# A change to a kernel

A Trainium2 kernel in raw Bass. Each change is traced through the code before it is run; then its result is given, and at the end why.

## The inputs

The reference program's inputs, by name, type and shape:

~~~text
x: float32 [16, 128, 256]
ctx_512: float32 [16, 128, 64]
L0_attn_Wk: float32 [256, 256]
L0_attn_bk: float32 [256]
L0_attn_Wv: float32 [256, 256]
L0_attn_bv: float32 [256]
L0_attn_Wr: float32 [256, 256]
L0_attn_br: float32 [256]
L0_attn_Wo: float32 [256, 256]
L0_attn_bo: float32 [256]
L0_attn_tmk: float32 [1, 1, 256]
L0_attn_tmv: float32 [1, 1, 256]
L0_attn_tmr: float32 [1, 1, 256]
L0_attn_time_decay: float32 [256]
L0_attn_time_first: float32 [256]
L0_ffn_rn_pre1: float32 [256]
L0_ffn_rn_pre2: float32 [256]
L0_ffn_rn_post1: float32 [256]
L0_ffn_rn_post2: float32 [256]
L0_ffn_rn_post: float32 [256]
L0_ffn_w_gate: float32 [256, 1024]
L0_ffn_w_up: float32 [256, 1024]
L0_ffn_w_down: float32 [1024, 256]
L0_ffn_router_w: float32 [256, 8]
L0_ffn_router_scale: float32 [256]
L0_ffn_per_expert_scale: float32 [8]
L0_ffn_we_gate: float32 [8, 256, 128]
L0_ffn_we_up: float32 [8, 256, 128]
L0_ffn_we_down: float32 [8, 128, 256]
L1_attn_Wq: float32 [2048, 256]
L1_attn_Wk: float32 [512, 256]
L1_attn_Wv: float32 [512, 256]
L1_attn_Wo: float32 [256, 2048]
L1_attn_qn_w: float32 [128]
L1_attn_kn_w: float32 [128]
L1_xattn_Wq: float32 [256, 256]
L1_xattn_Wkv_expand: float32 [512, 64]
L1_xattn_Wout: float32 [256, 256]
L1_ffn_w_gate: float32 [1024, 256]
L1_ffn_w_up: float32 [1024, 256]
L1_ffn_w_down: float32 [256, 1024]
~~~

## The kernel

This version passes the check below. Parts that the changes do not touch are left out, as marked.

~~~python
from contextlib import ExitStack
import numpy as np
import concourse.bass as bass
from concourse import mybir
ALU = mybir.AluOpType
ACT = mybir.ActivationFunctionType
AX = mybir.AxisListType
F32 = mybir.dt.float32
BF16 = mybir.dt.bfloat16
F32R = mybir.dt.float32r
I32 = mybir.dt.int32
P = 128
NB = 16
# ... lines 14 to 22 left out
ROW = P + 1
# ... lines 24 to 31 left out
HEADS, KVH, DH = 16, 4, 128
# ... lines 33 to 38 left out
ROWS = {}
_at = 0
for _name, _n in (("L0_attn_bo", D), ("L0_ffn_rn_post1", D), ("L0_ffn_rn_post2", D),
                  ("L0_ffn_rn_post", D), ("L1_attn_qn_w", DH), ("L1_attn_kn_w", DH),
                  ("L0_ffn_per_expert_scale", EXPERTS)):
    ROWS[_name] = slice(_at, _at + _n)
    _at += _n
ROWS_N = _at
CONST = {}
_at = 0
for _name, _n in (("ident", P), ("cos", P), ("sin", P), ("window", P), ("causal", P),
                  ("odd", 1), ("half", 2), ("below", P), ("iota", P), ("row", 1), ("order", EXPERTS)):
    CONST[_name] = slice(_at, _at + _n)
    _at += _n
CONST_N = _at
# ... lines 54 to 58 left out
class Own:
    def __init__(self, engine, sem):
        self.engine, self.sem, self.n = engine, sem, 0
    def did(self, instruction):
        instruction.then_inc(self.sem, 1)
        self.n += 1
        return self.n
    def wait(self, n=None):
        self.engine.wait_ge(self.sem, self.n if n is None else n)
    def again(self):
        self.wait()
# ... lines 70 to 80 left out
def load(nc, net):
# ... lines 82 to 88 left out
    sp.dma_start(net.const[:], dram["const"]).then_inc(net.in_const, 16)
# ... lines 90 to 95 left out
    sp.dma_start(net.rows[:], dram["rows"]).then_inc(net.in_rows, 16)
# ... lines 97 to 99 left out
    for tile, source in ((net.gate0, dram["gate0"]), (net.up0, dram["up0"]), (net.down0, dram["down0"]),
                         (net.egu, dram["egu"]), (net.edown, dram["edown"])):
        sp.dma_start(tile[:], source).then_inc(net.in_ffn0, 16)
def split_keys(pool, own, net, t):
    odd = net.const[:, CONST["odd"]].broadcast_to([P, 2 * P])
    keys = (net.first_keys[:, t, :] if t < 4 else net.later_keys[:, t - 4, :]).bitcast(F32)
    key_parts = net.key_parts[:, t % 4, :]
    own.wait(own.did(pool.tensor_tensor(key_parts, keys, odd, ALU.mult)))
# ... lines 108 to 117 left out
def load_late(nc, net):
    for tile, source in ((net.xwq, net.dram["xwq"]), (net.xwkv, net.dram["xwkv"]), (net.xwout, net.dram["xwout"]),
                         (net.gate1, net.dram["gate1"]), (net.up1, net.dram["up1"]), (net.down1, net.dram["down1"])):
        nc.sync.dma_start(tile[:], source).then_inc(net.in_late, 16)
# ... lines 122 to 124 left out
def inverse_root(pool, own, out, value, scratch, scale, eps, half):
    own.wait(own.did(pool.tensor_scalar(scratch, value, scale, eps, ALU.mult, ALU.add)))
    return pool.tensor_tensor(out, scratch, half, ALU.pow)
def scale_of(pool, own, net, scratch, aggregated, ready, first, end, widen=1.0):
    of = slice(first, end)
    pool.wait_ge(aggregated, end)
    inverse_root(pool, own, net.rstd[:, of], net.mean_var[:, of, 1], scratch[:, of], widen, widen * LN_EPS,
                 net.half[:, of]).then_inc(ready, 1)
def layer_norm_scale(pool, own, net, scratch, aggregated, ready, head):
    for first, end in ((0, head), (head, NB)):
        scale_of(pool, own, net, scratch, aggregated, ready, first, end)
def rwkv(nc, net, sem):
    with ExitStack() as ctx:
        def sb(name, shape, dt=F32):
            return ctx.enter_context(nc.sbuf_tensor(name, shape, dt))
# ... lines 140 to 152 left out
        scratch, shift = sb("rw_scratch", [P, NB]), sb("rw_shift", [P, NB])
# ... lines 154 to 185 left out
        def tokens(tile, back=0, c=None):
            rows = tile[:, 0:KC * GB * ROW].rearrange("p (g w) -> p g w", w=ROW)[:, :, 1 - back:ROW - back]
            return rows if c is None else rows[:, GB * c:GB * c + GB, :]
        def chunk(tile, c, at=0):
            return tile[:, CHUNK * c + at:CHUNK * c + at + CHUNK]
        def before(name, c=None):
# ... lines 192 to 194 left out
        def by_row(tile, c=None):
            rows = tile[:].rearrange("p c (j t) -> p (c j) t", t=P)
            return rows if c is None else rows[:, GB * c:GB * c + GB, :]
# ... lines 198 to 204 left out
        def _(pool):
# ... lines 206 to 210 left out
            own.did(pool.memset(net.half[:], -0.5))
            own.wait(own.n)
            scale_of(pool, own, net, scratch, aggregated, rstd_ready, 0, GB)
            pool.memset(net.ones[:], 1.0).then_inc(preset, 1)
            for first, end in ((GB, 2 * GB), (2 * GB, NB)):
                scale_of(pool, own, net, scratch, aggregated, rstd_ready, first, end)
# ... lines 217 to 224 left out
            scale_of(pool, own, net, scratch, first_aggregated, first_rstd, 0, GB, float(HD))
        @block.tensor
        def _(pe):
# ... lines 228 to 235 left out
            def project(g, m):
                first = isinstance(g, int) and g == 0
                for oc in range(KC):
# ... lines 239 to 241 left out
                    for step, (w, h) in enumerate(((w_high, h_high), (w_low, h_high), (w_high, h_low))):
# ... lines 243 to 252 left out
            def bias(g):
# ... lines 254 to 258 left out
                bo = net.rows[0:1, ROWS["L0_attn_bo"]].unsqueeze(1).broadcast_to([1, 2, D])
# ... lines 260 to 271 left out
            ident = net.const[:, CONST["ident"]]
            pe.wait_ge(net.in_const, 16)
            pe.wait_ge(preset, 8)
            def one(g, first, last):
# ... lines 276 to 278 left out
                if first:
                    pe.wait_ge(net.in_rwkv[3], 16)
                    pe.wait_ge(net.in_rows, 16)
# ... lines 282 to 295 left out
        def _(act):
            own = Own(act, own_act)
            def round_w(m):
                act.wait_ge(net.in_rwkv[m], 16)
                for now in range(2):
                    for c in range(KC):
                        factor = col(TMK + 2 * m, c) if now else keep[:, KC * m + c:KC * m + c + 1]
                        act.activation(w_high[:, m, now, c, :], net.rwkv_w[:, m, c, :], ACT.Copy,
                                       scale=factor).then_inc(w_rounded, 1)
# ... lines 305 to 328 left out
            def weigh(g):
# ... lines 330 to 335 left out
                own.wait(own.n - KC)
                act.activation(tokens(e2), tokens(e2), ACT.Exp, scale=-1.0).then_inc(weight, 1)
                own.wait()
# ... lines 339 to 375 left out
        def _(dve):
            own = Own(dve, own_dve)
            def scan(g):
# ... lines 379 to 382 left out
                for c in range(KC):
                    own.wait(own.n - KC + 1 + c)
# ... lines 385 to 396 left out
            def divide(g):
                dve.wait_ge(er_read, g + 1)
                for i in range(2):
                    own.did(dve.reciprocal(by_pair(den, i), by_pair(den, i)))
                    own.wait()
# ... lines 402 to 404 left out
            def accumulate(g):
# ... lines 406 to 413 left out
                own.wait(own.n - 1)
                own.did(dve.tensor_tensor(by_row(den), before("bb"), by_row(rho), ALU.add))
                own.wait(own.n - 1)
                dve.tensor_tensor(tokens(e2v), by_row(rho), tokens(v), ALU.mult).then_inc(v_read, 1)
                own.wait()
# ... lines 419 to 423 left out
                own.wait()
# ... lines 425 to 435 left out
            def measure_first():
                own.wait()
# ... lines 438 to 440 left out
            def statistics(g):
# ... lines 442 to 444 left out
                own.wait()
# ... lines 446 to 451 left out
            def split_w(m):
                dve.wait_ge(net.in_rwkv[m], 16)
                for now in range(2):
                    for c in range(KC):
                        factor = col(TMK + 2 * m, c) if now else keep[:, KC * m + c:KC * m + c + 1]
                        dve.wait_ge(w_rounded, 2 * KC * m + KC * now + c + 1)
                        dve.scalar_tensor_tensor(w_low[:, m, now, c, :], net.rwkv_w[:, m, c, :], factor,
# ... lines 459 to 483 left out
            own.wait()
# ... lines 485 to 509 left out
        self.units, self.lag, self.at = units, lag, at
# ... lines 511 to 518 left out
        return self.unit(t if isinstance(t, int) else s + 2, u) % 2
    def head_bank(self, t, s):
        return self.head(t if isinstance(t, int) else s + 2) % 2
def pairs(engine, one, steps=NB):
    for s in range(2):
        one(s, s, s == 0, False)
    with engine.Fori(1, steps // 2 - 1) as p:
        for s in range(2):
            one(2 * p + s, s, False, False)
    for s in range(2):
        one(steps - 2 + s, s, False, s == 1)
def earlier(t, s, u, n, units):
    return (t, s, u - n) if u >= n else (t - 1, 1 - s, u - n + units)
def gqa(nc, net, sem):
    VW, HALVES, LEAD = 32, 2 * NB, 3
    FOLD = 4
    SLOTS, KEYS = 6, 4
    WIDEN = float(HD)
    PARTS = 4
    TR, O = 6, 7
    with ExitStack() as ctx:
        def sb(name, shape, dt=F32):
            return ctx.enter_context(nc.sbuf_tensor(name, shape, dt))
        h_tok = sb("gq_h_tok", [P, 2, D])
        h_parts = sb("gq_h_parts", [P, 2, KV_HEADS * 4, PARTS, HD], F32R)
        h_t = sb("gq_h_t", [P, SLOTS, BANK], F32R)
        kbd = net.kbd
        values = sb("gq_values", [P, 2, KV_HEADS, VW])
        least = sb("gq_least", [P, 2, 2, 4, 4])
        least_parts = sb("gq_least_parts", [P, 2, 4, P], F32R)
        least_t = sb("gq_least_t", [P, 2, BANK], F32R)
        chosen, minus = sb("gq_chosen", [P, 2]), sb("gq_minus", [P, 2, P], F32R)
        weights_t = sb("gq_weights_t", [P, 8, BANK])
# ... lines 552 to 557 stand in the diff
        keys_in, keys_split, keys_set = net.keys_in, net.keys_split, net.keys_set
        h_split = sem("gq_h_split")
        tables_set = sem("gq_tables_set")
        ones_set, chosen_set = sem("gq_ones_set"), sem("gq_chosen_set")
        values_in = sem("gq_values_in")
        normed = sem("gq_normed")
        h_turned, h_taken = sem("gq_h_turned"), sem("gq_h_taken")
        scored = sem("gq_scored")
        topped = sem("gq_topped")
        least_high, least_split = sem("gq_least_high"), sem("gq_least_split")
        least_turned, least_taken = sem("gq_least_turned"), sem("gq_least_taken")
        shifted = sem("gq_shifted")
        weighed = sem("gq_weighed")
        attended = sem("gq_attended")
        out_taken = sem("gq_out_taken")
        out_turned = sem("gq_out_turned")
        inverted = sem("gq_inverted")
        out_read = sem("gq_out_read")
        added = sem("gq_added")
        own_pool = sem("gq_own_pool")
        aggregated_ffn, rstd_ffn = sem("gq_aggregated_ffn"), sem("gq_rstd_ffn")
        block = ctx.enter_context(nc.Block("gqa"))
        def out_bank(n):
            return {HALVES - 3: 0, HALVES - 2: 1}.get(n, O)
        def set_by(t):
            return 64 * (t // 2) + 64
        @block.sync
        def _(sp):
            for t in range(2, NB):
                sp.wait_ge(keys_split, t + 1)
                sp.wait_ge(keys_set[t % 2], set_by(t - 2))
                if t >= KEYS:
                    sp.wait_ge(shifted, 8 * (t - KEYS) + 8)
# ... lines 591 to 594 left out
        def _(pool):
# ... lines 596 to 600 left out
            def split_h(t):
# ... lines 602 to 606 left out
                own.wait(own.did(pool.tensor_tensor(h_parts[:, s, :, 0:2, :], h, ones, ALU.mult)))
                pool.tensor_tensor(h_parts[:, s, :, 2:4, :], h, h_parts[:, s, :, 0:2, :].bitcast(F32),
                                   ALU.subtract).then_inc(h_split, 1)
            def fetch_values(t):
                if t >= 2:
                    pool.wait_ge(attended, 2 * t - 2)
                pool.tensor_copy(values[:, t % 2, :, 0:HD],
                                 net.ctx[:, t, :].rearrange("p (h d) -> p h d", d=HD)).then_inc(values_in, 1)
            def add(t):
                pool.wait_ge(out_read, 2 * t + 2)
                pool.tensor_tensor(net.x[:, t, :], net.x[:, t, :], out.rearrange("p c g j d -> p (c g j d)"),
                                   ALU.add).then_inc(added, 1)
            for t in range(3):
                split_h(t)
            pool.wait_ge(aggregated, NB - GB)
            inverse_root(pool, own, net.rstd[:, GB:NB], net.mean_var[:, GB:NB, 1], scratch[:, GB:NB], WIDEN,
                         WIDEN * LN_EPS, net.half[:, GB:NB]).then_inc(rstd_ready, 1)
            pool.memset(values[:], 0.0).then_inc(ones_set, 1)
            pool.wait_ge(ones_set, 1)
            pool.memset(values[:, :, :, HD:HD + 1], 1.0).then_inc(ones_set, 1)
            pool.wait_ge(ones_set, 2)
            pool.wait_ge(net.in_ctx, 16)
            fetch_values(0)
            for t in range(NB):
                if t >= 2:
                    add(t - 2)
                if t + 3 < NB:
                    split_h(t + 3)
                if t + 1 < NB:
                    fetch_values(t + 1)
                if t == 0:
                    pool.wait_ge(net.keys_in[2], 16)
                if t + KEYS < NB:
# ... lines 640 to 645 stand in the diff
            add(NB - 2)
            add(NB - 1)
        @block.tensor
        def _(pe):
            ident = net.const[:, CONST["ident"]]
            def turn_head(n):
                pe.wait_ge(h_split, n // 2 + 1)
                if n % 2 and n >= 3:
                    pe.wait_ge(least_taken, (n - 3) // 2 + 1)
                need(pe, h_taken, n)
                for j in range(4):
                    at = KV_HEADS * j + 4 * (n % 2)
                    mm = pe.transpose(ps[:, TR, j * P:j * P + P],
                                      h_parts[:, n // 2 % 2, at:at + 4].bitcast(F32), ident)
                mm.then_inc(h_turned, 1)
            def scores(n, j):
                if j == 0:
                    pe.wait_ge(h_taken, n + 1)
                    pe.wait_ge(keys_set[n // 2 % 2], set_by(n // 2))
                need(pe, topped, 4 * n + j - 1)
                pe.matmul(ps[:, j % 2, :], h_t[:, n % SLOTS, j * P:j * P + P], kbd[n // 2 % KEYS][:, n % 2, :, :],
                          start=True, stop=True).then_inc(scored, 1)
            def turn_least(t):
                pe.wait_ge(least_split, t + 1)
                pe.wait_ge(h_taken, min(2 * t + 3, HALVES))
                for j in range(4):
                    mm = pe.transpose(ps[:, TR, j * P:j * P + P], least_parts[:, t % 2, j].bitcast(F32), ident)
                mm.then_inc(least_turned, 1)
            def shifted_scores(n):
                pe.wait_ge(least_taken, n // 2 + 1)
                pe.wait_ge(tables_set, 2)
                for v in range(4):
                    g = 32 * v
                    need(pe, weighed, 4 * (n - 1) + v + 1)
# ... lines 680 to 759 left out
        def _(dve):
# ... lines 761 to 788 left out
                need(dve, added, n // 2)
                dve.tensor_tensor(out[:, n % 2], heads(n)[:, :, :, 0:HD], wide(rsum[:, n % 2], [P, 4, 4, HD]),
                                  ALU.mult).then_inc(out_read, 1)
            def measure(t):
                dve.wait_ge(added, t + 1)
                dve.bn_stats(net.stats[:, t, :], net.x[:, t, :])
            for t in range(3):
                normalise(t)
            dve.tensor_reduce(chosen[:], net.const[:, CONST["ident"]].rearrange("p (v c e) -> p c v e", v=4, e=2)[:, 0:2],
                              AX.XY, ALU.add).then_inc(chosen_set, 1)
            for b in range(GB, NB):
                dve.bn_aggr(net.mean_var[:, b, :], net.stats[:, b, :]).then_inc(aggregated, 1)
            for n in range(-LEAD, HALVES + 1):
                if n >= 2:
                    divide(n - 2)
                for j in range(4):
                    if n + LEAD < HALVES:
                        minimum(n + LEAD, j)
                    if j == 1 and n >= 0 and n % 2 == 0 and n // 2 + 3 < NB:
                        if n == 2:
                            dve.wait_ge(rstd_ready, 1)
                        normalise(n // 2 + 3)
                    if j == 2 and n >= 5 and n % 2 and n // 2 < NB:
                        measure(n // 2 - 2)
                if n % 2 == 0 and n + LEAD < HALVES:
                    split_least((n + LEAD) // 2)
                if n == HALVES - 3:
                    for b in range(NB - GB):
                        dve.bn_aggr(net.mean_var[:, b, :], net.stats[:, b, :]).then_inc(aggregated_ffn, 1)
                if n == HALVES:
                    dve.wait_ge(rstd_ffn, 1)
                    for b in range(6):
                        normalise_ffn(dve, net, b)
# ... lines 822 to 827 stand in the diff
    tile, base, extra = ((net.gate0, PRE1, 1.0), (net.up0, PRE1, 1.0), (net.egu, PRE2, 1.0),
                         (net.router_w, RSCALE, float(D) ** -0.5))[i // 2]
    c = i % 2
    pool.tensor_scalar(tile[:, c, :], tile[:, c, :], net.fvec[:, base + c:base + c + 1], extra, ALU.mult, ALU.mult)
def ffn_norm_scale(pool, own, net, a, b, of):
    var, rstd, half = net.mean_var[:, of, 1], net.rstd[:, of], net.half[:, of]
    a, b = a[:, of], b[:, of]
    own.wait(own.did(inverse_root(pool, own, rstd, var, a, 1.0, LN_EPS, half)))
    own.wait(own.did(pool.tensor_tensor(a, rstd, rstd, ALU.mult)))
    own.wait(own.did(pool.tensor_tensor(a, a, var, ALU.mult)))
    own.wait(own.did(inverse_root(pool, own, b, a, a, 1.0, RMS_EPS, half)))
    return pool.tensor_tensor(rstd, rstd, b, ALU.mult)
def normalise_ffn(dve, net, b):
    return dve.tensor_scalar(net.ffn_y[:, b, :], net.x[:, b, :], net.mean_var[:, b, 0:1], net.rstd[:, b:b + 1],
                             ALU.subtract, ALU.mult)
def experts(nc, net, sem, lasting):
    STEPS, PAIRS, XINS, OUTS = HC, TILES // 2, 4, 3
    CHUNKS, WIDE = 12, 4 * P
    DONE = 6
    with ExitStack() as ctx:
        def sb(name, shape, dt=F32):
            return ctx.enter_context(nc.sbuf_tensor(name, shape, dt))
        def at(name, kb, shape, dt=F32):
            return nc.alloc_sbuf_tensor_at(name, shape, dt, offset=net.places["wq"] + int(1024 * kb))
        y, h_t = net.ffn_y, at("ex_h_t", 16, [P, KC, NB * P])
        near = at("ex_near", 16, [P, TOP, NB, P], BF16)
        far, far_parts = at("ex_far", 24, [P, TOP, NB, TILES]), at("ex_far_parts", 29, [P, TOP, NB, 2, TILES], BF16)
        picked = at("ex_picked", 34, [P, TOP, NB, EXPERTS])
        over, behind = at("ex_over", 35, [P, EXPERTS, NB]), at("ex_behind", 35.5, [P, TILES, EXPERTS])
        prob, code = at("ex_prob", 36, [P, NB, EXPERTS]), at("ex_code", 36.5, [P, NB, EXPERTS])
        choice = at("ex_choice", 37, [P, TOP, NB, EXPERTS])
        slots, chosen = at("ex_slots", 38, [P, NB, EXPERTS]), at("ex_chosen", 38.5, [P, EXPERTS, NB])
        running = at("ex_running", 39, [P, EXPERTS * NB + 1])
# ... lines 861 to 878 left out
        scratch, scratch2 = sb("ex_scratch", [P, NB]), sb("ex_scratch2", [P, NB])
        scratch3, eps = sb("ex_scratch3", [P, 3, NB]), sb("ex_eps", [P, GB])
        top, total = sb("ex_top", [P, NB]), sb("ex_total", [P, NB])
# ... lines 882 to 937 left out
        def row(name):
            return net.rows[:, ROWS[name]]
# ... lines 940 to 942 left out
        def _(sp):
# ... lines 944 to 946 left out
            rows = net.ffn_rows.rearrange("(b p) d -> p b d", p=P)
            sp.wait_ge(normed, NB - GB - DONE)
            sp.dma_start(rows[:, 0:NB - GB, :], y[:, 0:NB - GB, :]).then_inc(rows_out, 16)
            sp.wait_ge(normed, NB - DONE)
            sp.dma_start(rows[:, NB - GB:NB, :], y[:, NB - GB:NB, :]).then_inc(rows_out, 16)
# ... lines 952 to 963 left out
        def _(pool):
            own = Own(pool, own_pool)
            def link(instruction):
                own.wait(own.did(instruction))
            def normalise(first_b, end, n):
# ... lines 969 to 971 left out
                pool.tensor_tensor(norm[:, n, of], scratch3[:, n, of], net.half[:, 0:end - first_b],
# ... lines 973 to 991 left out
            ffn_norm_scale(pool, own, net, scratch, scratch2, slice(NB - GB, NB)).then_inc(rstd_ready, 1)
            link(pool.memset(eps[:], RMS_EPS))
            for q in range(STEPS):
                for m, (hi, lo, w) in enumerate(parts(q)):
# ... lines 996 to 1030 left out
        def _(pe):
            ident = net.const[:, CONST["ident"]]
# ... lines 1033 to 1064 left out
            def count():
                pe.wait_ge(marked, 2)
                pe.matmul(ps[:, COUNT, 0:P], net.const[:, CONST["below"]], chosen[:].rearrange("p e b -> p (e b)"),
# ... lines 1068 to 1072 left out
            def find_tokens():
# ... lines 1074 to 1076 left out
                for n, (i, b) in enumerate(steps):
# ... lines 1078 to 1081 left out
            def gate_up(g, q):
# ... lines 1083 to 1093 left out
                for m, full in enumerate((gate_full, up_full)):
                    hi, lo, _ = parts(q)[m]
                    for n, (w, h) in enumerate(((hi, h_high), (lo, h_high), (hi, h_low))):
# ... lines 1097 to 1102 left out
            def down(g, q):
# ... lines 1104 to 1109 left out
                for n, (h, w) in enumerate(((high, hi), (high, lo), (low, hi))):
# ... lines 1111 to 1127 left out
            def slot_gate_up(k, of):
# ... lines 1129 to 1134 left out
                for j in range(2):
                    steps = [(s, w, c) for s, w in ((s_high, hi), (s_high, lo), (s_low, hi)) for c in range(KC)]
                    for n, (s, w, c) in enumerate(steps):
# ... lines 1138 to 1148 left out
            def slot_down(k, of):
# ... lines 1150 to 1153 left out
                for j in range(2):
                    for n, (t, w) in enumerate(((t_high, w_high), (t_high, w_low), (t_low, w_high))):
# ... lines 1156 to 1199 left out
        def _(act):
# ... lines 1201 to 1217 left out
            def square(first_b, end, n, source):
                for b in range(first_b, end):
                    need(act, squared[n], b)
                    act.activation(junk[:, n, :], source(b), ACT.Square, scale=float(D) ** -0.5,
# ... lines 1222 to 1241 left out
            def late(n):
                for g, at in enumerate((3, 6, 9, 12)):
# ... lines 1244 to 1247 left out
                for g, at in enumerate((8, 10, 15)):
# ... lines 1249 to 1319 left out
        def _(dve):
            own = Own(dve, own_dve)
            def link(instruction):
                own.wait(own.did(instruction))
# ... lines 1324 to 1330 left out
            iota = net.const[:, CONST["iota"]]
            def choose(i):
                link(dve.tensor_reduce(best[:, i, :], prob[:], AX.X, ALU.max))
                link(dve.tensor_tensor(code[:], prob[:], wide(best[:, i, :], each), ALU.is_equal))
                link(dve.tensor_tensor(code[:], code[:], net.const[:, CONST["order"]].unsqueeze(1).broadcast_to(each),
# ... lines 1336 to 1346 left out
            def clear_ends():
                own.did(dve.memset(running[:, 0:1], 0.0))
                own.did(dve.memset(starts[:, EXPERTS:EXPERTS + 1], float(TOP * NB * P)))
                own.did(dve.memset(tile_base[:, 0:1], 0.0))
            def run():
                dve.wait_ge(marked, 1)
                own.wait()
# ... lines 1354 to 1358 left out
            def find_weights():
# ... lines 1360 to 1362 left out
                of_chosen(row("L0_ffn_per_expert_scale").unsqueeze(1).unsqueeze(1).broadcast_to([P, TOP, NB, EXPERTS]),
# ... lines 1364 to 1374 left out
            def find_slots():
                link(dve.tensor_tensor_scan(tile_base[:, 1:], net.ones[:, 0:EXPERTS], tiles[:], 0.0,
                                            ALU.mult, ALU.add))
                link(dve.scalar_tensor_tensor(shift[:], tile_base[:, 0:EXPERTS], float(P), starts[:, 0:EXPERTS],
# ... lines 1379 to 1386 left out
            def find_blocks():
# ... lines 1388 to 1392 left out
                link(dve.scalar_tensor_tensor(within[:], block_of[:], -float(P), place[:], ALU.mult, ALU.add))
                link(dve.tensor_scalar(within[:], within[:], float(P), None, ALU.add))
# ... lines 1395 to 1404 left out
            def spread_far():
                dve.tensor_scalar(far_parts[:, :, :, 1, :], far[:], net.const[:, CONST["row"]], None,
                                  ALU.mult).then_inc(spread, 1)
            def read_tokens():
                dve.wait_ge(placed, 1)
                link(dve.tensor_copy(token_f[:], ps[:, COUNT, TILES:2 * TILES]))
                link(dve.scalar_tensor_tensor(token_f[:], ps[:, COUNT, 0:TILES], float(P), token_f[:],
# ... lines 1412 to 1441 left out
            def scale_dense(b, source):
                dve.scalar_tensor_tensor(dense[:, b, :], source, norm[:, 0, b:b + 1], row("L0_ffn_rn_post1"),
# ... lines 1444 to 1449 left out
            def scale_mixture(g):
                dve.wait_ge(norm_ready[1], g + 1)
                for b in range(GB * g, GB * g + GB):
                    own.did(dve.scalar_tensor_tensor(first[:, b, :], first[:, b, :], norm[:, 1, b:b + 1],
                                                     row("L0_ffn_rn_post2"), ALU.mult, ALU.mult))
                own.wait()
# ... lines 1456 to 1459 left out
            def scale_sum(first_b, end, norms):
                dve.wait_ge(norm_ready[2], norms)
                for b in range(first_b, end):
                    mm = dve.scalar_tensor_tensor(first[:, b, :], first[:, b, :], norm[:, 2, b:b + 1],
                                                  row("L0_ffn_rn_post"), ALU.mult, ALU.mult)
                    if b < end - 1 or end > GB * EARLY:
                        own.did(mm)
                if end > GB * EARLY:
                    own.wait()
                else:
                    mm.then_inc(summed_scaled, 1)
            def add_sum(first_b, end):
                for b in range(first_b, end):
                    own.did(dve.tensor_tensor(net.x[:, b, :], net.x[:, b, :], first[:, b, :], ALU.add))
                own.wait()
# ... lines 1475 to 1501 left out
            def last():
# ... lines 1503 to 1507 left out
                for i, first_b in enumerate((NB - 4, NB - 2)):
# ... lines 1509 to 1512 left out
                for i, first_b in enumerate((NB - 4, NB - 2)):
# ... lines 1514 to 1590 left out
                            split_experts(n)
                    if g >= EARLY:
                        late(STEPS * (g - EARLY) + q)
                if own.n:
                    own.again()
            last()
def windowed(nc, net, sem):
    PIECES = ["v", "k", "q0", "q1", "q2", "q3", "o0", "o1", "o2", "o3"]
    LOW_BY_DVE, LOW_BY_POOL = ["v", "k", "q0", "q1", "o2", "o3"], ["q2", "q3", "o0", "o1"]
    U = KVH
    ORDER = [("p", -1, 3), ("q", 0, 1), ("h", 1, 0), ("p", 0, 0), ("q", 0, 2), ("p", 0, 1),
             ("q", 0, 3), ("p", 0, 2), ("k", 1, 0), ("q", 1, 0)]
    PJ, SC, TR, AV, OUT = 0, 2, 4, 6, 7
    K = 2
    def bank_of(what, g=0):
        return TR + next(i for i, (w, _, h) in enumerate(ORDER) if (w, h) == (what, g)) % 2
    def number(what, t, g=0):
        if what == "h" and isinstance(t, int) and t == 0:
            return 0
        if what == "q" and g >= 2 and isinstance(t, int) and t == NB - 1:
            return 6 * t + 2 + g
        return 6 * t + {"h": -2, "k": 1, "q": (2, 3, 5, 6)[g]}[what]
    with ExitStack() as ctx:
        def sb(name, shape, dt=F32):
            return ctx.enter_context(nc.sbuf_tensor(name, shape, dt))
        h_tok, h_high = sb("wi_h_tok", [P, 2, D]), sb("wi_h_high", [P, 2, KC, P], F32R)
        h_low = sb("wi_h_low", [P, 2, KC, P], F32R)
        values = sb("wi_values", [P, 2, KVH * DH])
        raw, square = sb("wi_raw", [P, 3, 4, DH]), sb("wi_square", [P, 2, 4, DH])
        straight, crossed = sb("wi_straight", [P, 3, 4, DH]), sb("wi_crossed", [P, 3, 4, DH])
        q_t, k_t = sb("wi_q_t", [P, 2, 4, P]), sb("wi_k_t", [P, 2, KVH, P])
        weights, weights_t = sb("wi_weights", [P, 2, 4, P]), sb("wi_weights_t", [P, 2, BANK])
        out_high, out_low = sb("wi_out_high", [P, 2, 4, P], F32R), sb("wi_out_low", [P, 2, 4, P], F32R)
# ... lines 1624 to 1630 stand in the diff
        scratch, scratch2 = sb("wi_scratch", [P, NB]), sb("wi_scratch2", [P, 4])
        eps = sb("wi_eps", [P, 4])
        mask, ident_b = sb("wi_mask", [P, 4, P], BF16), sb("wi_ident", [P, P], BF16)
        ps = ctx.enter_context(nc.psum_tensor("wi_psum", [P, 8, BANK], F32))
        aggregated = sem("wi_aggregated")
        rstd_ready = sem("wi_rstd")
        tables_ready = sem("wi_tables")
        w_rounded = sem("wi_w_rounded")
        low_dve, low_pool = sem("wi_low_dve"), sem("wi_low_pool")
        h_low_ready = sem("wi_h_low")
        out_low_ready = sem("wi_out_low")
        normed = sem("wi_normed")
        projected = sem("wi_projected")
        proj_taken = sem("wi_proj_taken")
        squared = sem("wi_squared")
        summed = sem("wi_summed")
        parts = sem("wi_parts")
        rotated = sem("wi_rotated")
        scaled = sem("wi_scaled")
        turned = sem("wi_turned")
        turned_taken = sem("wi_turned_taken")
        turned_p = sem("wi_turned_p")
        turned_p_taken = sem("wi_turned_p_taken")
        scored = sem("wi_scored")
        bias_ready = sem("wi_bias")
        weighed = sem("wi_weighed")
        inverted = sem("wi_inverted")
        normalised = sem("wi_normalised")
        attended = sem("wi_attended")
        attended_taken = sem("wi_attended_taken")
        output = sem("wi_output")
        added = sem("wi_added")
        own_dve, own_pool = sem("wi_own_dve"), sem("wi_own_pool")
# ... lines 1664 to 1690 left out
        def _(pool):
            own = Own(pool, own_pool)
            def link(instruction):
                own.wait(own.did(instruction))
            link(pool.memset(eps[:], DH * RMS_EPS))
            layer_norm_scale(pool, own, net, scratch, aggregated, rstd_ready, 1)
            def find_scale(what, t, s, g):
# ... lines 1698 to 1702 left out
                found = pool.tensor_tensor(scale[:, scale_at], scratch2[:], net.half[:, 0:4], ALU.pow)
# ... lines 1704 to 1707 left out
            def join(what, t, s, g):
# ... lines 1709 to 1712 left out
                if what == "k":
                    link(added_up)
                    added_up = pool.tensor_tensor(straight[:, at], straight[:, at],
                                                  wide(scale[:, scale_at], [P, 4, DH]), ALU.mult)
# ... lines 1717 to 1744 left out
        def _(pe):
            ident = net.const[:, CONST["ident"]]
# ... lines 1747 to 1785 left out
            def project(what, t, s, g):
# ... lines 1787 to 1795 left out
                for n, (h, w) in enumerate(((h_high, hi), (h_high, lo), (h_low, hi))):
# ... lines 1797 to 1812 left out
            def attend(t, s, g):
# ... lines 1814 to 1816 left out
                pe.matmul(ps[:, AV, :], values[:, s, g * DH:g * DH + DH], weights_t[:, g % 2],
                          start=True, stop=True).then_inc(attended, 1)
            def project_out(t, g):
# ... lines 1820 to 1826 left out
                for n, (out, w) in enumerate(((out_high, hi), (out_high, lo), (out_low, hi))):
# ... lines 1828 to 1943 left out
        def _(dve):
            own = Own(dve, own_dve)
            def link(instruction):
                own.wait(own.did(instruction))
# ... lines 1948 to 1964 left out
            def rotate(what, t, s, g):
# ... lines 1966 to 1981 left out
                cos = tables[f"cos_{what}"]
                def over_heads(table):
                    return table.unsqueeze(1).broadcast_to([P, 4, table.shape[-1]])
                dve.tensor_tensor(straight[:, at], raw[:, at], over_heads(cos[:]), ALU.mult).then_inc(parts, 1)
            def rotate_crossed(what, t, s, g):
# ... lines 1987 to 1989 left out
                sin, half = tables[f"sin_{what}"], DH // 2
                def over_heads(table):
                    return table.unsqueeze(1).broadcast_to([P, 4, table.shape[-1]])
                for to, source in ((slice(0, half), slice(half, DH)), (slice(half, DH), slice(0, half))):
                    dve.tensor_tensor(crossed[:, at, :, to], raw[:, at, :, source], over_heads(sin[:, to]),
# ... lines 1995 to 1999 left out
            def shift(t, g):
                w = U * t + g
                own.wait()
# ... lines 2003 to 2021 left out
            def one(t, s, first, last):
                for g in range(U):
                    if g == 0 and not last:
                        normalise(t + 1, 1 - s)
                    if g == 3:
                        take_weights(t, 2)
                        if not last:
                            rotate_crossed("q", t + 1, 1 - s, 0)
                    maximum(t, g)
                    if g < 3 and (g > 0 or not first):
                        pt, _, pg = earlier(t, s, g, 1, U)
                        take_weights(pt, pg)
                    shift(t, g)
                    items = [item for item in ahead(t, s, g, last) if item[0] != "v"]
                    for item in items[:1]:
                        rotate(*item)
                        rotate_crossed(*item)
                    invert(t, g)
                    if g == 1 and not first:
                        finish(t - 1)
                    if g > 0 or not first:
                        pt, _, pg = earlier(t, s, g, 1, U)
                        split_out(pt, pg)
                    for item in items[1:]:
                        rotate(*item)
                    if g == 0 and not last:
                        split_h(t + 1, 1 - s)
                own.again()
            aggregate(dve, net, aggregated)
            dve.wait_ge(rstd_ready, 1)
            normalise(0, 0)
            take_low(dve, LOW_BY_DVE[0], low_dve)
            split_h(0, 0)
# ... lines 2055 to 2075 stand in the diff
            for item in FIRST_ITEMS:
                rotate(*item)
                rotate_crossed(*item)
            for name in LOW_BY_DVE[4:]:
                take_low(dve, name, low_dve)
            pairs(dve, one)
            take_weights(NB - 1, 3)
            split_out(NB - 1, 3)
            finish(NB - 1)
def cross(nc, net, sem):
    U, VW = 4, 32
    SCALE = float(XHD) ** -0.5
    ORDER = [("p", 0), ("p", 1), ("p", 2), ("p", 3), ("h", 0), ("o", 0)]
    TR, AV, PJ = 4, 6, 7
    def bank_of(what, u=0):
        return TR + ORDER.index((what, u)) % 2
    def number(what, t, u=0):
        if what == "h":
            return 0 if isinstance(t, int) and t == 0 else 5 * t - 4
        return 5 * t + 2 + u - (isinstance(t, int) and t == NB - 1)
    def begun(t, n):
        return not (isinstance(t, int) and t < n)
    with ExitStack() as ctx:
        def sb(name, shape, dt=F32):
            return ctx.enter_context(nc.sbuf_tensor(name, shape, dt))
        h_tok, h_t = sb("cr_h_tok", [P, 2, D]), sb("cr_h_t", [P, KC, P])
        context = sb("cr_context", [CTX, 2, P])
        qk, kbd = sb("cr_qk", [P, 2, 2, KC, P]), sb("cr_keys_diagonal", [P, 2, KC, 2, P])
        values = sb("cr_values", [P, 2, XHEADS, VW])
        weights, weights_t = sb("cr_weights", [P, 2, U, BANK]), sb("cr_weights_t", [P, U, BANK])
        top, out_t = sb("cr_top", [P, 2, 4]), sb("cr_out_t", [P, BANK])
        rsum, out = sb("cr_rsum", [P, XHEADS]), sb("cr_out", [P, KC, U, 2, XHD])
        out_f = sb("cr_out_f", [P, KC, P])
        scratch = sb("cr_scratch", [P, NB])
# ... lines 2110 to 2142 left out
        def _(pool):
            own = Own(pool, own_pool)
            layer_norm_scale(pool, own, net, scratch, aggregated, rstd_ready, 1)
# ... lines 2146 to 2148 left out
            def one(t, s, first, last):
                pool.wait_ge(proj_taken, 2 * t + 1)
                need(pool, scored, U * (t - 1))
                for c in range(KC):
                    pool.tensor_tensor(kbd[:, s, c], qk[:, s, 1, c:c + 1, :].broadcast_to([P, 2, P]),
                                       wide(net.const[:, CONST["half"]], [P, 2, P]), ALU.mult).then_inc(spread, 1)
                split_ffn1(t)
                own.again()
            def split_ffn1(t):
# ... lines 2158 to 2163 left out
                own.wait()
# ... lines 2165 to 2169 left out
        def _(pe):
            ident = net.const[:, CONST["ident"]]
# ... lines 2172 to 2352 left out
        def _(dve):
            own = Own(dve, own_dve)
            def link(instruction):
                own.wait(own.did(instruction))
# ... lines 2357 to 2361 left out
            def shift(t, s, u):
                dve.wait_ge(scored, U * t + u + 1)
                rows = ps[:, u, :].rearrange("p (j t) -> p j t", t=P)
                link(dve.tensor_reduce(top[:, u % 2, :], rows, AX.X, ALU.max))
                if begun(t, 2):
                    dve.wait_ge(turned, number("p", t - 2, u) + 1)
                dve.tensor_tensor(weights[:, s, u].rearrange("p (j t) -> p j t", t=P), rows,
# ... lines 2369 to 2397 left out
            dve.tensor_copy(ident_b[:], net.const[:, CONST["ident"]]).then_inc(tables_ready, 1)
            dve.tensor_copy(mask[:], net.const[:, CONST["causal"]].unsqueeze(1)
# ... lines 2400 to 2405 left out
def silu_ffn(nc, net, sem):
    with ExitStack() as ctx:
        def sb(name, shape, dt=F32):
            return ctx.enter_context(nc.sbuf_tensor(name, shape, dt))
# ... lines 2410 to 2413 left out
        scratch = sb("ff_scratch", [P, NB])
# ... lines 2415 to 2438 left out
        def _(pool):
            own = Own(pool, net.own_last)
            layer_norm_scale(pool, own, net, scratch, aggregated, rstd_ready, GB)
        @block.tensor
        def _(pe):
            ident = net.const[:, CONST["ident"]]
# ... lines 2445 to 2451 left out
            def gate_up(g, q):
# ... lines 2453 to 2455 left out
                for m, (hi, lo, full) in enumerate(((net.gate1_high, net.gate1_low, gate_full),
                                                    (net.up1_high, net.up1_low, up_full))):
                    for n, (w, h) in enumerate(((hi, h_high), (lo, h_high), (hi, h_low))):
# ... lines 2459 to 2464 left out
            def down(g, q):
# ... lines 2466 to 2468 left out
                for n, (h, w) in enumerate(((high, net.down1_high), (high, net.down1_low),
# ... lines 2470 to 2528 left out
                                      ALU.subtract).then_inc(h_split, 1)
                for q in range(HC):
                    dve.wait_ge(silu_done, HC * g + q + 1)
                    dve.wait_ge(up_full, HC * g + q + 1)
                    dve.tensor_tensor(gated[:, q % 2, :], gated[:, q % 2, :], ps[:, 2 * (q % 2) + 1, :],
                                      ALU.mult).then_inc(hidden_ready, 1)
                    if q == 0 and not first:
                        finish(g - 1)
                    dve.wait_ge(high_ready, HC * g + q + 1)
                    need(dve, down_done, HC * g + q - 1)
                    dve.tensor_tensor(low[:, q % 2, :], gated[:, q % 2, :], high[:, q % 2, :].bitcast(F32),
                                      ALU.subtract).then_inc(low_ready, 1)
                    if q == 2 and not last:
                        normalise(g + 1)
            aggregate(dve, net, aggregated)
            dve.wait_ge(rstd_ready, 1)
            normalise(0)
            dve.wait_ge(rstd_ready, 2)
            rounds(dve, one)
            finish(NG - 1)
def decoder(nc, dram):
    with ExitStack() as ctx:
        def sb(name, shape, dt=F32):
            return ctx.enter_context(nc.sbuf_tensor(name, shape, dt))
        def placed(name, shape):
            net.places[name] = nc.sbuf_base
            return sb(name, shape)
        def sem(name):
            return ctx.enter_context(nc.semaphore(name))
        net = Net()
        net.dram, net.places, net.spent = dram, {}, []
        net.fvec, net.rows, net.const = sb("fvec", [P, KC * len(FVEC)]), sb("rows", [P, ROWS_N]), sb("const", [P, CONST_N])
        net.x, net.ctx = sb("x", [P, NB, D]), sb("ctx", [P, NB, CTX])
        net.stats = sb("stats", [P, NB, 6])
# ... lines 2563 to 2568 stand in the diff
        net.in_rwkv, net.in_ctx = [sem(f"in_rwkv{m}") for m in range(4)], sem("in_ctx")
        net.in_ffn0, net.in_attn1, net.in_late = sem("in_ffn0"), sem("in_attn1"), sem("in_late")
        net.in_x = [sem(f"in_x{g}") for g in range(NG)]
        net.ffn_rows = nc.dram_tensor("ffn_rows", (NB * P, D), F32, kind="Internal").ap()
        net.slot_y = nc.dram_tensor("slot_y", (TILES * P, D), F32, kind="Internal").ap()
        third_stage, spent_by_third = ctx.enter_context(ExitStack()), []
        def sem_of_third(name):
            spent_by_third.append(third_stage.enter_context(nc.semaphore(name)))
            return spent_by_third[-1]
        with ExitStack() as early:
            def early_sb(name, shape):
                net.places[name] = nc.sbuf_base
                return early.enter_context(nc.sbuf_tensor(name, shape, F32))
            net.gate0, net.up0 = early_sb("gate0", [P, KC, HIDDEN]), early_sb("up0", [P, KC, HIDDEN])
            net.egu = early_sb("egu", [P, KC, EXPERTS * 2 * P])
            net.down0, net.edown = early_sb("down0", [P, HC, D]), early_sb("edown", [P, EXPERTS, D])
            net.first_keys = in_place(nc, "gq_first_keys", net.places["wk"], [P, 4, 2 * P])
            net.later_keys = in_place(nc, "gq_later_keys", net.places["wq"], [P, NB - 4, 2 * P])
            net.key_parts = in_place(nc, "gq_key_parts", net.places["wv"], [P, 4, 2 * P])
            net.kbd_all = in_place(nc, "gq_keys_diagonal", net.places["wo"], [P, 4 * KV_HEADS * P])
            net.kbd = [net.kbd_all[:, KV_HEADS * P * i:KV_HEADS * P * (i + 1)].rearrange("p (c v t) -> p c v t", c=2, t=P)
                       for i in range(4)]
            net.ffn_y = nc.alloc_sbuf_tensor_at("ffn_y", [P, NB, D], F32, offset=net.places["wq"])
            net.keys_in = [sem(f"gq_keys_in{i}") for i in range(3)]
            net.keys_split, net.zeroed = sem("gq_keys_split"), sem("gq_zeroed")
            net.keys_set = [sem(f"gq_keys_set{s}") for s in range(2)]
            net.own_keys = sem("gq_own_keys")
            with ExitStack() as second_stage:
                spent_by_second = []
                def sem_of_second(name):
                    spent_by_second.append(second_stage.enter_context(nc.semaphore(name)))
                    return spent_by_second[-1]
                with ExitStack() as first_stage:
# ... lines 2602 to 2610 left out
        net.xwq, net.xwout = sb("xwq", [P, KC, D]), sb("xwout", [P, KC, D])
        net.xwkv, net.own_last = sb("xwkv", [CTX, 2 * D]), sem("own_last")
        net.gate1, net.up1 = placed("gate1", [P, KC, HIDDEN]), placed("up1", [P, KC, HIDDEN])
        net.down1 = placed("down1", [P, HC, D])
        windowed(nc, net, sem)
        third_stage.close()
        net.gate1_high, net.up1_high = sb("gate1_high", [P, KC, HIDDEN], F32R), sb("up1_high", [P, KC, HIDDEN], F32R)
        net.down1_high = sb("down1_high", [P, HC, D], F32R)
        net.gate1_low, net.up1_low, net.down1_low = (
            in_place(nc, f"{n}_low", net.places[n], w.shape)
            for n, w in (("gate1", net.gate1), ("up1", net.up1), ("down1", net.down1)))
        cross(nc, net, sem)
        silu_ffn(nc, net, sem)
def constants():
    const = np.zeros((P, CONST_N), np.float32)
    p = np.arange(P)
    const[:, CONST["ident"]] = np.eye(P)
    inv_freq = (1.0 / np.float32(THETA) ** (np.arange(0, DH, 2, dtype=np.float32) / np.float32(DH))).astype(np.float32)
    angle = p[:, None].astype(np.float32) * inv_freq[None, :]
    const[:, CONST["cos"]] = np.tile(np.cos(angle.astype(np.float64)), 2)
    const[:, CONST["sin"]] = np.concatenate([-np.sin(angle.astype(np.float64)), np.sin(angle.astype(np.float64))], 1)
    distance = p[:, None] - p[None, :]
    const[:, CONST["window"]] = np.where((distance >= 0) & (distance <= WINDOW), 0.0, FAR)
    const[:, CONST["causal"]] = np.where(distance >= 0, 0.0, FAR)
    const[:, CONST["odd"]] = (p[:, None] // HD) % 2
    const[:, CONST["half"]] = (p[:, None] // XHD) % 2 == np.arange(2)[None, :]
    e = np.arange(EXPERTS)
    const[:, CONST["below"]] = p[:, None] < p[None, :]
    const[:, CONST["order"]] = EXPERTS - e[None, :]
    const[:, CONST["iota"]] = p[None, :]
    const[:, CONST["row"]] = p[:, None]
    return const
def laid_out(inputs):
# ... lines 2644 to 2648 left out
    return {
# ... lines 2650 to 2653 left out
        "rows": np.broadcast_to(np.concatenate([a[n] for n in ROWS]), (P, ROWS_N)),
        "const": constants(),
# ... lines 2656 to 2678 left out
~~~

## The check

Each version is built for the chip and then run in the instruction-level simulator with its race detector on. The run must end, and the outputs must be finite and agree with the reference within bounds. A version can fail by a data race, a semaphore race, a deadlock, NaN or inf, wrong values, a read of memory that it has not written, or a refusal by the build. The simulator fills memory that was never written with NaN and refuses most reads of bytes that still belong to an earlier tile.

## Change 1, to the kernel above

~~~diff
--- before.py
+++ after.py
@@ -552,6 +552,7 @@
         out_t = sb("gq_out_t", [P, 2, BANK])
         rsum, out = sb("gq_rsum", [P, 2, 4, 4]), sb("gq_out", [P, 2, 4, 4, HD])
         scratch, scratch2 = sb("gq_scratch", [P, NB]), sb("gq_scratch2", [P, NB])
+        norm_w = sb("gq_norm_w", [P, 2, DH])
         ps = ctx.enter_context(nc.psum_tensor("gq_psum", [P, 8, BANK], F32))
         aggregated = sem("gq_aggregated")
         rstd_ready = sem("gq_rstd")
@@ -640,6 +641,8 @@
                     next_keys(t + KEYS)
                 if FOLD <= t < FOLD + 8:
                     fold_ffn0(pool, net, t - FOLD)
+                if t == NB - 3:
+                    rotation_tables(pool, own, net, norm_w)
                 own.again()
             pool.wait_ge(aggregated_ffn, NB - GB)
             ffn_norm_scale(pool, own, net, scratch, scratch2, slice(0, NB - GB)).then_inc(rstd_ffn, 1)
@@ -822,6 +825,22 @@
             measure(NB - 2)
             divide(HALVES - 1)
             measure(NB - 1)
+def rotation_tables(pool, own, net, scratch):
+    pool.wait_ge(net.in_rows, 16)
+    half = DH // 2
+    rows = {"q": ROWS["L1_attn_qn_w"], "k": ROWS["L1_attn_kn_w"]}
+    w = {"q": scratch[:, 0, :], "k": scratch[:, 1, :]}
+    for name, factor in (("q", 1.0), ("k", float(DH) ** 0.5)):
+        own.did(pool.tensor_scalar(w[name], net.rows[:, rows[name]], factor, factor, ALU.mult, ALU.add))
+    own.wait()
+    for name in ("q", "k"):
+        own.did(pool.tensor_tensor(net.tables[f"cos_{name}"], w[name], net.const[:, CONST["cos"]], ALU.mult))
+    own.wait()
+    for name in ("q", "k"):
+        for to, source in ((0, half), (half, 0)):
+            at = CONST["sin"].start + to
+            own.did(pool.tensor_tensor(net.tables[f"sin_{name}"][:, to:to + half], w[name][:, source:source + half],
+                                       net.const[:, at:at + half], ALU.mult))
 def fold_ffn0(pool, net, i):
     if i == 0:
         pool.wait_ge(net.in_ffn0, 16 * 6)
@@ -1624,7 +1643,7 @@
         raw_w = {"v": net.wv, "k": net.wk, "q": net.wq, "o": net.wo}
         w_high = {n: sb(f"wi_w{n}_high", w.shape, F32R) for n, w in raw_w.items()}
         w_low = {n: in_place(nc, f"wi_w{n}_low", net.places[f"w{n}"], w.shape) for n, w in raw_w.items()}
-        tables = {n: sb(f"wi_{n}", [P, DH]) for n in ("cos_q", "sin_q", "cos_k", "sin_k")}
+        tables = net.tables
         sums, scale = sb("wi_sums", [P, 3, 4]), sb("wi_scale", [P, 5, 4])
         top, bias = sb("wi_top", [P, 2, 4]), sb("wi_bias", [P, 2, 4])
         total, inverse = sb("wi_total", [P, 2, 4]), sb("wi_inverse", [P, 2, 4])
@@ -2055,21 +2074,6 @@
             for name in LOW_BY_DVE[1:4]:
                 take_low(dve, name, low_dve)
             dve.wait_ge(rstd_ready, 2)
-            for name, row, factor in (("q", "L1_attn_qn_w", 1.0), ("k", "L1_attn_kn_w", float(DH) ** 0.5)):
-                w = net.rows[:, ROWS[row]]
-                half = DH // 2
-                own.did(dve.scalar_tensor_tensor(tables[f"cos_{name}"][:], w, 1.0, net.const[:, CONST["cos"]],
-                                                 ALU.add, ALU.mult))
-                for to, source in ((0, half), (half, 0)):
-                    own.did(dve.scalar_tensor_tensor(
-                        tables[f"sin_{name}"][:, to:to + half], w[:, source:source + half], 1.0,
-                        net.const[:, CONST["sin"].start + to:CONST["sin"].start + to + half], ALU.add, ALU.mult))
-                own.wait()
-                if factor != 1.0:
-                    for table in ("cos", "sin"):
-                        own.did(dve.tensor_scalar(tables[f"{table}_{name}"][:], tables[f"{table}_{name}"][:],
-                                                  factor, None, ALU.mult))
-                    own.wait()
             dve.tensor_copy(ident_b[:], net.const[:, CONST["ident"]]).then_inc(tables_ready, 1)
             dve.tensor_copy(mask[:], net.const[:, CONST["window"]].unsqueeze(1)
                             .broadcast_to([P, 4, P])).then_inc(tables_ready, 1)
@@ -2563,6 +2567,8 @@
         net.mean_var, net.rstd = sb("mean_var", [P, NB, 2]), sb("rstd", [P, NB])
         net.ones, net.half = sb("ones", [P, P]), sb("minus_half", [P, NB * EXPERTS])
         net.router_w = sb("router_w", [P, KC, EXPERTS])
+        net.tables = {"cos_q": net.rows[:, ROWS["L1_attn_qn_w"]], "cos_k": net.rows[:, ROWS["L1_attn_kn_w"]],
+                      "sin_q": net.const[:, CONST["cos"]], "sin_k": net.const[:, CONST["sin"]]}
         net.wq, net.wk = placed("wq", [P, KC, HEADS * DH]), placed("wk", [P, KC, KVH * DH])
         net.wv, net.wo = placed("wv", [P, KC, KVH * DH]), placed("wo", [P, HEADS, D])
         net.in_fvec, net.in_const, net.in_rows = sem("in_fvec"), sem("in_const"), sem("in_rows")
~~~

### Trace

1. The hunks in order.
   - `gqa` gains `norm_w`, an fp32 `[P, 2, DH]` SBUF tile: 2·128·4 = 1024 bytes per partition.
   - The Pool loop of `gqa` calls `rotation_tables(pool, own, net, norm_w)` at `t == NB - 3`, which is t = 13.
   - The new function waits on `in_rows`, then issues eight Pool instructions on `norm_w`, two slices of `net.rows`, and the `cos` and `sin` slices of `net.const`.
   - `windowed` drops four 512-byte tiles and takes `tables = net.tables`.
   - The DVE table block in `windowed` goes, with its `own.did` and `own.wait` calls.
   - `decoder` defines `net.tables`: `cos_q` over the `L1_attn_qn_w` row, `cos_k` over the `L1_attn_kn_w` row, `sin_q` over `const` cos, `sin_k` over `const` sin.

2. Shapes and layout. Each `ROWS` entry for qn_w and kn_w has DH = 128 columns. `CONST["cos"]` and `CONST["sin"]` have P = 128 columns each. All four tables are therefore `[P, 128]` fp32, as the dropped tiles were. `rows` is loaded from `np.broadcast_to(..., (P, ROWS_N))`, so every partition has its own weights. The slices are disjoint from `L0_attn_bo`, from the post-norm rows and from `L0_ffn_per_expert_scale`.

3. Arithmetic. `tensor_scalar(w, row, factor, factor, mult, add)` gives factor·row + factor = factor·(1 + row). For q the factor is 1.0. For k it is sqrt(128), which the old block multiplied in after adding 1. The cos table becomes factor·(1+row)·cos, as before. For sin, `(to, source)` runs (0, 64) and (64, 0): columns 0:64 get w[64:128]·sin[0:64], and columns 64:128 get w[0:64]·sin[64:128]. That is the old pairing. Only rounding can differ.

4. Is any original overwritten before its last read?
   - Instructions 1 and 2 read both rows into `norm_w`, and `own.wait()` follows.
   - Instructions 3 and 4 write `cos_q` and `cos_k` over those rows while reading `const` cos. A second `own.wait()` follows.
   - Instructions 5 and 6 (`sin_q`) write over `const` cos, whose last readers have completed.
   - Instructions 7 and 8 (`sin_k`) read and write `const` sin in place, at identical columns, with the weight from `norm_w`.
   - The loop puts q first, so the originals of sin are read by instructions 5 and 6 before 7 and 8 replace them.

5. Between instructions 5/6 and 7/8 there is no wait. Does instruction 7, writing sin[0:64], race with instruction 5 reading it? The Trainium skill's GPSIMD page says a Q7 core starts the next instruction as soon as it finishes its own share of the previous one, each core serving its own 16 partitions. The stale case it names needs partitions written by a different core. Here both instructions use the same partitions on every lane, so each core has done its share of 5 before beginning 7. This is a write after a read, not a read of a pending write. The two halves within q or k touch disjoint output columns. On the chip the hazard likely closes by per-core order; that does not show that the race detector accepts the pair.

6. Are the loads complete? `in_rows` gets one DMA of 16, from `load`, and `pool.wait_ge(net.in_rows, 16)` needs exactly that. For `const`, the function itself has no wait. The PE waits `net.in_const` ≥ 16 in the `rwkv` block. The new access is a whole block later than the PE wait and sits under the ordering between blocks.

7. Who else touches those bytes from t = 13 in `gqa` up to `windowed`? Printed uses of `const` in `gqa` are `ident`. In `experts` they are `ident`, `below`, `iota`, `row` and `order`. In `windowed` they are `ident` and `window`; in `cross`, `ident`, `half` and `causal`. Printed row reads in `experts` are post1, post2, post and per_expert_scale. None is a converted slice. The only printed readers of the original cos, sin, qn_w and kn_w were in the removed block. No reload of `rows` or `const` is printed.

8. Semaphore count on Pool. The loop over t is a Python `range(NB)`, so the call is issued once. `own.n` grows by 2, then 2, then 4. The first wait covers two increments, the second four, and the `own.again()` directly after the call waits for all eight. Each goes through `own.did`, so the Python count and the semaphore stay equal. The next Pool work is `add(12)` at t = 14, which touches `net.x` and `out`, not the tables. Folding ends at t = 11, so it is not beside the call.

9. Can the call block for ever? Its only foreign wait is `in_rows`, which an earlier block has already waited on through the PE. The rest are Pool's own completions. DVE waiting on `added` is merely delayed. No cycle forms.

10. Consumers in `windowed`. `rotate` takes `cos[:]` and `table.unsqueeze(1).broadcast_to([P, 4, ...])`; `rotate_crossed` slices `sin[:, to]`. The table values are now access patterns instead of tensor handles. Chained slicing of a pattern occurs already, as in `.rearrange(...)[:, 0:2]`, and the table accesses use patterns in the same way. The Pool writes completed through `own.again()` before the `gqa` block ended, so DVE reads finished tables.

11. What went with the removed block? Its own waits ordered table writes before the copies and rotations. The following `ident_b` and `mask` copies read untouched slices and still increment `tables_ready` to 2. `dve.wait_ge(rstd_ready, 2)` stays. The Python own count and the semaphore start lower by the same amount, so later `own.wait(...)` calls keep their offsets. The `take_low` bodies are left out; nothing printed shows one relying on a table wait.

12. Legality and space. All new operands are fp32 SBUF; no PSUM operand is given to Pool. In-place elementwise use has equal input and output patterns. `norm_w` is fully written in instructions 1 and 2 before being read. `gqa` grows by 1024 bytes and `windowed` shrinks by 2048. The `gqa` total cannot be formed from the printed lines.

13. Weighing. The riskiest new access is the in-place overwrite of `const` sin after `sin_q` reads it. On the chip it likely closes through same-partition order on each Q7 core, and the overwrite of cos closes through the second `own.wait()`. A small residue remains in the unformed space total and in the left-out lines. The forecast is that the version passes.

Verdict before the run: it passes the check (chance of passing: 85 in 100).

### Result

The version passed the check. It also gave the right result on a Trainium2 chip.

## Why change 1 passed

A near version was refused by the build:

~~~text
AssertionError: ran out of SBUF while allocating tensor ex_scratch3 (dt.float32[128, 3, 16]); need 192B, have 32B (base=229312, top=229344)
  line 2676, in kernel: decoder(nc, dram)
  line 2609, in decoder: experts(nc, net, sem_of_third, sem)
  line 894, in experts: scratch3, eps = sb("ex_scratch3", [P, 3, NB]), sb("ex_eps", [P, GB])
  line 863, in sb: return ctx.enter_context(nc.sbuf_tensor(name, shape, dt))
~~~

From that version to this one:

~~~diff
--- before.py
+++ after.py
@@ -829,12 +829,17 @@
     pool.wait_ge(net.in_rows, 16)
     half = DH // 2
-    for i, (name, row, factor) in enumerate((("q", "L1_attn_qn_w", 1.0), ("k", "L1_attn_kn_w", float(DH) ** 0.5))):
-        w = scratch[:, i, :]
-        own.wait(own.did(pool.tensor_scalar(w, net.rows[:, ROWS[row]], factor, factor, ALU.mult, ALU.add)))
-        pool.tensor_tensor(net.tables[f"cos_{name}"][:], w, net.const[:, CONST["cos"]], ALU.mult)
+    rows = {"q": ROWS["L1_attn_qn_w"], "k": ROWS["L1_attn_kn_w"]}
+    w = {"q": scratch[:, 0, :], "k": scratch[:, 1, :]}
+    for name, factor in (("q", 1.0), ("k", float(DH) ** 0.5)):
+        own.did(pool.tensor_scalar(w[name], net.rows[:, rows[name]], factor, factor, ALU.mult, ALU.add))
+    own.wait()
+    for name in ("q", "k"):
+        own.did(pool.tensor_tensor(net.tables[f"cos_{name}"], w[name], net.const[:, CONST["cos"]], ALU.mult))
+    own.wait()
+    for name in ("q", "k"):
         for to, source in ((0, half), (half, 0)):
             at = CONST["sin"].start + to
-            pool.tensor_tensor(net.tables[f"sin_{name}"][:, to:to + half], w[:, source:source + half],
-                               net.const[:, at:at + half], ALU.mult)
+            own.did(pool.tensor_tensor(net.tables[f"sin_{name}"][:, to:to + half], w[name][:, source:source + half],
+                                       net.const[:, at:at + half], ALU.mult))
 def fold_ffn0(pool, net, i):
     if i == 0:
@@ -2563,5 +2568,6 @@
         net.ones, net.half = sb("ones", [P, P]), sb("minus_half", [P, NB * EXPERTS])
         net.router_w = sb("router_w", [P, KC, EXPERTS])
-        net.tables = {n: sb(f"wi_{n}", [P, DH]) for n in ("cos_q", "sin_q", "cos_k", "sin_k")}
+        net.tables = {"cos_q": net.rows[:, ROWS["L1_attn_qn_w"]], "cos_k": net.rows[:, ROWS["L1_attn_kn_w"]],
+                      "sin_q": net.const[:, CONST["cos"]], "sin_k": net.const[:, CONST["sin"]]}
         net.wq, net.wk = placed("wq", [P, KC, HEADS * DH]), placed("wk", [P, KC, KVH * DH])
         net.wv, net.wo = placed("wv", [P, KC, KVH * DH]), placed("wo", [P, HEADS, D])
~~~

The version could most easily have broken in two places, space and the overwriting of shared inputs.

Space: the tables are now written in `gqa` and read in `windowed`, so they must live through `experts`. The near version gave them their own storage in `decoder`, `net.tables = {n: sb(f"wi_{n}", [P, DH]) ...}`: 4 · 128 · 4 = 2048 bytes per partition. The build refused `ex_scratch3`: need 192, have 32, so 160 short. This version lays the tables over `net.rows` and `net.const`, which are allocated already, and `decoder` grows by nothing for them. `norm_w`, 1024 bytes, is opened in the `ExitStack` of `gqa`.

Overwriting: `sin_q` lies on `CONST["cos"]` and the `cos` tables on the weight rows. Both rows go to `norm_w` first, then `own.wait()`; both cos tables follow, then the second `own.wait()`; only then is const cos overwritten. With q before k, `sin_q` reads the sin slice before `sin_k` replaces it. No wait parts those two; all start at partition 0, so on the chip each Q7 core meets the same partitions in its own order, as the Trainium skill's GPSIMD page describes, which does not show why the race detector let the pair pass. No printed line reads the four old slices afterwards.

The space rule comes from the message, the overwrite order from the code.

The trace in hindsight. Steps 4, 5 and 7 decided the aliasing: originals are consumed before they are replaced, and no printed line needs them later. Step 12 weighed only `gqa` and `windowed`. It missed the limit the near run shows, in `experts`, where 2048 lasting bytes would not fit; that `net.tables` allocates nothing is the closing fact. Steps 7, 11 and 12 leaned on left-out lines, among them other readers, the `take_low` bodies and the space total. The result settles the space doubt and the use of access patterns as tables in step 10. The values also came out right on the chip.

To carry over. When tables are built earlier so that they outlive another stage, add their bytes to that stage's SBUF peak. When they are instead laid over their own inputs, check that every input's last read precedes the overwrite, across all the tables that share it.
